# A change to a kernel

A Trainium2 kernel in Tile. Each change is traced through the code before it is run; then its result is given, and at the end why.

## The inputs

From the reference program:

~~~python
kernel_name = 'mk_adj_ffn_d1_adj_256_a23c91'
def setup_inputs(seed: int = 0):
    np.random.seed(seed)
    _w = jnp.asarray
    def _rec_inputs():
        import jax
        import jax.numpy as jnp
        _gk = jax.random.key(seed)
        x = -0.000929 + 1 * jax.random.normal(jax.random.fold_in(_gk, 1), (4096, 256), jnp.float32)
        _w = (1.0 + jnp.arange(4096, dtype=jnp.float32)) ** -0.5
        _w = _w / _w.mean()
        _pij = jnp.clip(0.0078125 * _w[:, None] * _w[None, :], 0.0, 1.0)
        _a = jax.random.uniform(jax.random.fold_in(_gk, 2), (4096, 4096)) < _pij
        adj = _a.astype(jnp.int32)
        return x, adj
    x, adj = _rec_inputs()
    def _L0_gnn_setup():
        import jax, jax.numpy as jnp
        import numpy as np
        N, IN_DIM, OUT_DIM, HEADS = (4096, 256, 256, 4)
        HEAD_DIM = OUT_DIM // HEADS
        NEG_INF = -9000000000000000.0
        LN_EPS = 1e-05
        key = jax.random.key(seed)
        ks = jax.random.split(key, 8)
        x = jax.random.normal(ks[0], (N, IN_DIM), dtype=jnp.float32)
        adj = jax.random.randint(ks[1], (N, N), 0, 2, dtype=jnp.int32)
        W = jax.random.normal(ks[2], (HEADS, IN_DIM, HEAD_DIM), dtype=jnp.float32) * (1.0 / np.sqrt(IN_DIM))
        a1 = jax.random.normal(ks[3], (HEADS, HEAD_DIM), dtype=jnp.float32) * (1.0 / np.sqrt(2 * HEAD_DIM))
        a2 = jax.random.normal(ks[4], (HEADS, HEAD_DIM), dtype=jnp.float32) * (1.0 / np.sqrt(2 * HEAD_DIM))
        Wr = jax.random.normal(ks[5], (IN_DIM, OUT_DIM), dtype=jnp.float32) * (1.0 / np.sqrt(IN_DIM))
        br = jax.random.normal(ks[6], (OUT_DIM,), dtype=jnp.float32) * 0.01
        gamma = jnp.ones((OUT_DIM,), dtype=jnp.float32)
        beta = jnp.zeros((OUT_DIM,), dtype=jnp.float32)
        return {'x': x, 'adj': adj, 'W': W, 'a1': a1, 'a2': a2, 'Wr': Wr, 'br': br, 'gamma': gamma, 'beta': beta}
    _L0_gnn_all = _L0_gnn_setup()
    _L0_gnn_in = {k: v for k, v in _L0_gnn_all.items() if k in ('W', 'a1', 'a2', 'Wr', 'br', 'gamma', 'beta', )}
    del _L0_gnn_all
    def _L0_ffn_setup():
        import jax, jax.numpy as jnp
        import numpy as np
        TOP_K = 2
        key = jax.random.key(seed)
        ks = jax.random.split(key, 4)
        B, L, D, H, E = (8, 4096, 256, 1024, 8)
        s = 0.02
        return {'x': jax.random.normal(ks[0], (B, L, D), jnp.float32), 'Wg': jax.random.normal(ks[1], (D, E), jnp.float32) * s, 'bg': jnp.zeros((E,), jnp.float32), 'W1': jax.random.normal(ks[2], (E, D, H), jnp.float32) * s, 'b1': jnp.zeros((E, H), jnp.float32), 'W2': jax.random.normal(ks[3], (E, H, D), jnp.float32) * s, 'b2': jnp.zeros((E, D), jnp.float32)}
    _L0_ffn_all = _L0_ffn_setup()
    _L0_ffn_in = {k: v for k, v in _L0_ffn_all.items() if k in ('Wg', 'bg', 'W1', 'b1', 'W2', 'b2', )}
    del _L0_ffn_all
    return {
        "x": x,
        "adj": adj,
        "L0_gnn_W": _L0_gnn_in["W"],
        "L0_gnn_a1": _L0_gnn_in["a1"],
        "L0_gnn_a2": _L0_gnn_in["a2"],
        "L0_gnn_Wr": _L0_gnn_in["Wr"],
        "L0_gnn_br": _L0_gnn_in["br"],
        "L0_gnn_gamma": _L0_gnn_in["gamma"],
        "L0_gnn_beta": _L0_gnn_in["beta"],
        "L0_ffn_Wg": _L0_ffn_in["Wg"],
        "L0_ffn_bg": _L0_ffn_in["bg"],
        "L0_ffn_W1": _L0_ffn_in["W1"],
        "L0_ffn_b1": _L0_ffn_in["b1"],
        "L0_ffn_W2": _L0_ffn_in["W2"],
        "L0_ffn_b2": _L0_ffn_in["b2"],
    }
~~~

## The kernel

This version passes the check below. Parts that the changes do not touch are left out, as marked.

~~~python
from contextlib import ExitStack
from functools import partial
import concourse.bass as bass
import concourse.tile as tile
from concourse import bass_isa, mybir
from concourse._compat import with_exitstack
from concourse.bass import ts
from concourse.masks import make_identity
F32 = mybir.dt.float32
I32 = mybir.dt.int32
BF16 = mybir.dt.bfloat16
AF = mybir.ActivationFunctionType
OP = mybir.AluOpType
AX = mybir.AxisListType
PSUM = bass.MemoryType.PSUM
P = 128
EPS = 1e-5
SLOPE = 0.2
SPREAD = 40.0
BIG = 1e30
# ... lines 21 to 27 stand in the diff
def over_partitions(vec, n):
    return bass.AP(tensor=vec.tensor, offset=vec.offset, ap=[[0, P], [1, n]])
@with_exitstack
def gat_then_moe(
    ctx: ExitStack,
    tc: tile.TileContext,
    x: bass.AP,
    adjT: bass.AP,
    W: bass.AP,
    a1: bass.AP,
    a2: bass.AP,
    Wr: bass.AP,
    br: bass.AP,
    gamma: bass.AP,
    beta: bass.AP,
    Wg: bass.AP,
    bg: bass.AP,
    W1: bass.AP,
    b1: bass.AP,
    W2: bass.AP,
    b2: bass.AP,
    out: bass.AP,
):
    nc = tc.nc
    N, D = x.shape
    H, _, K = W.shape
    E, _, F = W1.shape
    NT = N // P
    DC = D // P
    FC = F // P
    B = 512
    NB = N // B
    HB = 2
    R = HB * B
# ... lines 62 to 69 stand in the diff
    TB = B // P
    HK = H * K
    Q = 32
    const = ctx.enter_context(tc.tile_pool(name="const", bufs=1))
    small = ctx.enter_context(tc.tile_pool(name="small", bufs=3))
    arow = const.tile([2 * H, 2, K], F32)
    for side, vec in enumerate((a1, a2)):
        nc.gpsimd.dma_start(
            arow[ts(side, H)],
            bass.AP(tensor=vec.tensor, offset=vec.offset, ap=[[K, H], [0, 2], [1, K]]),
        )
    ident = const.tile([P, P], F32)
    make_identity(nc, ident)
    made = nc.cur_bb.bb.instructions[-1]
    lists = nc.dram_tensor("lists", [E * LIST, RW], F32, kind="Internal").ap()
    parts = nc.dram_tensor("parts", [NB, H, B], F32, kind="Internal").ap()
    residual = nc.dram_tensor("residual", [N, D], F32, kind="Internal").ap()
    wg = const.tile([P, DC, Q], F32)
    nc.vector.memset(wg, 0.0)
    bgb = const.tile([P, E], F32)
    def numbers(name, shape, pattern, base=0, step=0):
        t = const.tile(shape, F32, name=name)
        with tc.issue_after(made):
            nc.gpsimd.iota(
                t, pattern=pattern, base=base, channel_multiplier=step,
                allow_small_or_imprecise_dtypes=True,
            )
        return t
    order = numbers("order", [P, E], [[-1, E]], base=E)
    token = numbers("token", [P, NT], [[P, NT]], step=1)
    filled = numbers("filled", [P, E], [[LIST, E]])
    starts = numbers("starts", [P, E], [[LIST, E]])
    ahead = numbers("ahead", [P, P], [[1, P]], step=-1)
    before = const.tile([P, P], BF16)
    all1 = const.tile([P, P], BF16)
# ... lines 105 to 111 stand in the diff
        nc.vector.tensor_scalar(before, ahead, 0.0, None, op0=OP.is_gt)
        nc.vector.tensor_copy(token16, token[:, :2])
    others = const.tile([CH, E], F32)
    strayed = const.tile([P, 1], F32)
    def rows_of(mat, b):
        return mat[ts(b, B), :].rearrange("(t p) d -> p t d", p=P)
    def rstd_of(var, n, part=1.0):
        v = small.tile([P, n], F32, tag="v", name="v")
# ... lines 120 to 129 left out
    def root_steps(var, v, r, n, part=1.0, steps=3, sign=1):
        nc.vector.tensor_scalar(v, var, part, EPS, op0=OP.mult, op1=OP.add)
        yield
        nc.vector.tensor_scalar(
            r.bitcast(I32), v.bitcast(I32), -0.5, 1597463007.0, op0=OP.mult, op1=OP.add
        )
        yield
# ... lines 137 to 148 left out
        for _ in root_steps(var, v, r, n):
# ... lines 150 to 170 left out
    def forward(apart, stack):
        pools = ExitStack()
        moe = pools.enter_context(tc.tile_pool(name="moe", bufs=1))
        fin = pools.enter_context(tc.tile_pool(name="fin", bufs=1))
        ps = pools.enter_context(tc.tile_pool(name="ps", bufs=1, space=PSUM))
# ... lines 176 to 182 left out
            return fin.tile([P, TB, D], F32, tag="first", name=name, bufs=2)
# ... lines 184 to 187 left out
        def bank(shape, name):
            return ps.tile(shape, F32, tag="bank", name=name, bufs=3)
        tiny = fin.tile([P, 1], F32)
        nc.vector.memset(tiny, TINY)
        xr0 = moe.tile([CH, 2, RW], F32)
        xT0 = moe.tile([P, DC, TT], F32)
        w10 = moe.tile([P, DC, F], F32)
        b1r = moe.tile([E * FC, P], F32)
        bT = moe.tile([P, FC, E], F32)
        def turn_biases():
            pb = bank([P, E * FC], "pb")
            order_of(nc.tensor.transpose(pb, b1r, ident[: E * FC, : E * FC]))
            nc.vector.tensor_copy(bT, pb.rearrange("p (e f) -> p f e", e=E))
        plans = [moe]
        def moe_tile(name, shape, dtype=F32):
            return plans[0].tile(shape, dtype, name=name, bufs=1)
        def tables(tag, width):
            return {
                "expert": moe_tile(f"expert{tag}", [P, width]),
                "mark": moe_tile(f"mark{tag}", [P, width]),
                "own": moe_tile(f"own{tag}", [P, width, E]),
                "place": moe_tile(f"place{tag}", [P, width]),
                "rows": moe_tile(f"rows{tag}", [P, width]),
# ... lines 211 to 217 stand in the diff
            more = moe_tile(f"more{name}", [P, E, KT])
            less = moe_tile(f"less{name}", [P, E])
            nc.vector.tensor_scalar(less, n, least, None, op0=OP.subtract)
            nc.vector.tensor_tensor(
                more, less.unsqueeze(2).to_broadcast([P, E, KT]),
                steps.unsqueeze(1).to_broadcast([P, E, KT]), OP.is_gt,
            )
            tiles = moe_tile(f"tiles{name}", [P, E])
            nc.vector.tensor_reduce(tiles, more, AX.X, OP.add)
            return tiles
        def plan(t, width, n, tiles, used):
            wide = [P, width, E]
            upto, past, own, place = t["upto"], t["past"], t["own"], t["place"]
            nc.vector.tensor_copy(upto, tiles)
            for e in range(1, E):
                nc.vector.tensor_tensor(
                    upto[:, e : e + 1], upto[:, e : e + 1], upto[:, e - 1 : e], OP.add
                )
            nc.vector.tensor_tensor(
                past, upto.unsqueeze(1).to_broadcast(wide),
                num[:, :width].unsqueeze(2).to_broadcast(wide), OP.is_le,
            )
            nc.vector.tensor_reduce(t["expert"], past, AX.X, OP.add)
            nc.vector.tensor_tensor(past, past, tiles.unsqueeze(1).to_broadcast(wide), OP.mult)
            nc.vector.tensor_reduce(place, past, AX.X, OP.add)
            nc.vector.tensor_tensor(place, num[:, :width], place, OP.subtract)
            nc.vector.tensor_scalar(
                t["mark"], t["expert"], -1.0, float(E), op0=OP.mult, op1=OP.add
            )
            nc.vector.tensor_tensor(
                own, t["mark"].unsqueeze(2).to_broadcast(wide),
                order.unsqueeze(1).to_broadcast(wide), OP.is_equal,
            )
            if used is not None:
                nc.vector.tensor_tensor(
                    past, own, used.unsqueeze(1).to_broadcast(wide), OP.mult
                )
                nc.vector.tensor_reduce(t["rows"], past, AX.X, OP.add)
                nc.vector.tensor_tensor(place, place, t["rows"], OP.add)
            nc.vector.tensor_scalar(place, place, float(TT), None, op0=OP.mult)
            nc.vector.tensor_tensor(past, own, n.unsqueeze(1).to_broadcast(wide), OP.mult)
            nc.vector.tensor_reduce(t["rows"], past, AX.X, OP.add)
            nc.vector.tensor_tensor(t["rows"], t["rows"], place, OP.subtract)
            table = t["float"]
            nc.vector.tensor_scalar(table[:, 0], t["expert"], float(E - 1), None, op0=OP.min)
            nc.vector.scalar_tensor_tensor(
                table[:, 1], t["expert"], float(LIST), place, op0=OP.mult, op1=OP.add
            )
            nc.vector.tensor_scalar(
                table[:, 1], table[:, 1], filled[:, E - 1 :], None, op0=OP.min
# ... lines 268 to 274 stand in the diff
            nc.vector.tensor_tensor(took, t["upto"], tiles, OP.subtract)
            nc.vector.tensor_scalar(took, took, -1.0, float(width), op0=OP.mult, op1=OP.add)
            nc.vector.tensor_scalar(took, took, 0.0, None, op0=OP.max)
            nc.vector.tensor_tensor(took, took, tiles, OP.min)
            return took
        def plan_early():
            n = moe_tile("ne", [P, E])
            nc.vector.tensor_tensor(n, filled, starts, OP.subtract)
            tiles = whole("e", n, TT - 0.5)
            plan(early, EARLY, n, tiles, None)
            nc.vector.tensor_copy(used, taken(early, EARLY, tiles))
        def plan_mid():
            plans[0] = work
            mid.update(tables("m", MID))
            n = moe_tile("nm", [P, E])
            nc.vector.tensor_tensor(n, filled, starts, OP.subtract)
            left = moe_tile("leftm", [P, E])
            nc.vector.scalar_tensor_tensor(
                left, used, -float(TT), n, op0=OP.mult, op1=OP.add
            )
# ... lines 295 to 335 stand in the diff
                    t["past"], t["own"], others.unsqueeze(1).to_broadcast([CH, width, E]), OP.mult
                )
                nc.vector.tensor_reduce(theirs, t["past"], AX.X, OP.add)
                nc.vector.tensor_scalar(theirs, theirs, inside[:, 0:1], None, op0=OP.subtract)
                new = moe_tile(f"new{name}", [CH, width])
                nc.vector.tensor_scalar(new, t["place"], 0.0, None, op0=OP.is_equal)
                nc.vector.scalar_tensor_tensor(
                    new, t["expert"], float(E), new, op0=OP.is_lt, op1=OP.mult
                )
                nc.vector.tensor_tensor(theirs, theirs, new, OP.mult)
                nc.vector.tensor_tensor(
                    spare[:, :, :2], spare[:, :, :2],
                    theirs.unsqueeze(2).to_broadcast([CH, width, 2]), OP.add,
                )
                t["spare"] = spare
            zeros = moe_tile("zeros", [CH, WT // CH * RW])
            nc.gpsimd.memset(zeros, 0.0)
            ends = moe_tile("ends", [1, E], I32)
            nc.vector.tensor_copy(ends, filled[0:1, :])
            for e in range(E):
                end = nc.values_load(
                    ends[0:1, e : e + 1], engines=[mybir.EngineType.Pool],
                    min_val=e * LIST, max_val=e * LIST + N,
# ... lines 359 to 371 left out
        def queue(ins):
            if last[0] is not None:
                tc.add_manual_dep(
# ... lines 375 to 378 left out
                    reason="the order of the tiles in TensorE",
# ... lines 380 to 382 left out
        def order_of(ins):
            if ordered[0] or strict[0]:
                queue(ins)
            return ins.ins
        why = "the table holds nothing else"
        def entry(t, row, i, top):
            return nc.values_load(
                t["int"][0:1, row, i : i + 1], engines=[mybir.EngineType.SP],
# ... lines 391 to 407 stand in the diff
                    begun.append(nc.sync.dma_start(
                        xb[ts(a, Q), c], rows[:, here : here + Q].rearrange("(k p) d -> p k d", p=Q)
                    ))
            for ins in begun:
                for i in listed:
                    after(ins.ins, i, "rows of the tile")
        def load_first(t, i, w1):
            e = entry(t, 0, i, E - 1)
            nc.sync.dma_start(w1, W1[bass.ds(e, 1)].rearrange("o (c p) f -> p (o c) f", p=P))
        def turn_rows_of(xr, xT):
            for c in range(DC):
                pt = bank([P, TT], "pt")
                for k in range(TT // CH):
                    order_of(nc.tensor.transpose(pt[:, ts(k, CH)], xr[:, k, ts(c, P)], ident))
                if c % 2 == 0 or strict[0] or (ordered[0] and given_out):
                    nc.scalar.copy(xT[:, c, :], pt)
                else:
                    nc.vector.tensor_copy(xT[:, c, :], pt)
        given_out = []
        with ExitStack() as layer:
            gat = layer.enter_context(tc.tile_pool(name="gat", bufs=1))
# ... lines 429 to 514 left out
            acc = [
                [
                    ps.tile([P, B], F32, tag=f"acc{half}{i}", name=f"acc{half}{i}")
# ... lines 518 to 521 left out
            den = ps.tile([P, B], F32, tag="den")
# ... lines 523 to 563 left out
            def keep_turned(b, pt):
                if b in turned:
                    xT = turned[b]
                else:
                    xT = (first_large if b < 2 else large)("xT")
                    xT = xT.rearrange("p t d -> p (t d)").rearrange("p (c i) -> p c i", c=DC)
# ... lines 570 to 608 left out
            def factors(b, two, sc):
                here = slice(b * TB + two.start, b * TB + two.stop)
# ... lines 611 to 622 left out
                marks["top"] = nc.vector.tensor_scalar(
                    part.rearrange("p h t -> p t h"), sc[:, :, H:], 0.0, None, op0=OP.max
                ).ins
                nc.scalar.activation(part, part, AF.Exp, scale=SLOPE - 1.0)
                return part
            def sums_of_centred(blocks):
                po = bank([1, D], "po")
                parts = [(xb, r, t) for xb, r in blocks for t in range(TB)]
# ... lines 631 to 656 left out
            def room_turned(b):
                xT = first_large("xT").rearrange("p t d -> p (t d)")
                turned[b] = xT.rearrange("p (c i) -> p c i", c=DC)
            def first_phase(weigh, norms):
                nc.scalar.activation(warm, tiny, AF.Exp)
                first = rows_loaded(0)
# ... lines 663 to 816 left out
            def project_steps(b, apart):
                xT = turned[b]
                sc = small.tile([P, TB, 2 * H], F32, tag="sc", name="sc")
                rb = residuals("rb")
                here = slice(b * TB, (b + 1) * TB)
                cols, rows = sc[:, :, :H], sc[:, :, H:]
                if not apart:
                    nc.vector.memset(unit[:, here, :, 1], 1.0)
                for t0 in range(0, TB, 2):
# ... lines 826 to 833 left out
                    for t in pair:
                        ph = phs[t - t0]
# ... lines 836 to 851 left out
                turn = part.rearrange("p h t -> p t h")
                if apart:
                    marks["top"] = nc.vector.tensor_scalar(turn, rows, 0.0, None, op0=OP.max).ins
# ... lines 855 to 907 left out
            def rows_of_head(w, j, half, h):
                for g in range(K // Q):
                    here = h % 2 * K + g * Q
# ... lines 911 to 915 left out
            def weights_of_head(w, j, half, h):
                here = PLACE[h] * Q
# ... lines 918 to 921 left out
            def attend(w, j, halves, sums_first=None):
# ... lines 923 to 935 left out
                parts = (first_heads, other_heads)
# ... lines 937 to 945 left out
            def route_rows(b, xe):
                n = xe.shape[1]
                turned_rows = []
                for g in range(0, n, TB):
                    xT = large("xT").rearrange("p t d -> p (t d)")
# ... lines 951 to 960 left out
                for xT in turned_rows:
# ... lines 962 to 968 left out
                    lTs.append(small.tile([P, P], F32, tag="lT", name="lT", bufs=2))
# ... lines 970 to 978 left out
                full = [P, n, E]
# ... lines 980 to 994 left out
                    f = small.tile([P, n], F32, tag="first", name="first")
# ... lines 996 to 1016 left out
                on = small.tile([P, n + 1, E], BF16, tag="on", name="on", bufs=2)
# ... lines 1018 to 1041 left out
                at = small.tile([P, 2, n], I32, tag="at", name="at")
                nc.vector.tensor_copy(at, pos)
                if b == 0:
# ... lines 1045 to 1056 left out
                    po = bank([CH, E], "po")
# ... lines 1058 to 1072 left out
                    least = bank([CH, E], "least")
# ... lines 1074 to 1212 left out
            def last_block(b, u, z, given, xe):
# ... lines 1214 to 1231 left out
                ins = nc.vector.tensor_tensor(y, y, rb, OP.add).ins
# ... lines 1233 to 1241 left out
                r, _ = root_of(mv[:, :, 1], TB)
# ... lines 1243 to 1249 left out
                r, _ = root_of(mv[:, :, 1], TB)
# ... lines 1251 to 1277 left out
            if not apart:
                with tc.tile_pool(name="gen", bufs=2) as work:
                    home[0] = work
                    full = [P, H, B]
# ... lines 1282 to 1290 left out
                    for b in range(NB):
                        mine = range(b * B, (b + 1) * B)
                        rows, top = er0[:, 0], er0[:, 1]
# ... lines 1294 to 1344 left out
            else:
                with tc.tile_pool(name="sep", bufs=2) as work:
# ... lines 1347 to 1372 left out
                    def prepare_at(s):
                        for b in range(2, NB):
                            first = TB * b
# ... lines 1376 to 1388 left out
                    for a in range(NR):
# ... lines 1390 to 1409 left out
                                later = ers[(a + 1) % 2]
                                load_rows(later, (a + 1) * HB, HB, nc.scalar)
                        if a == 0:
                            mean_of_h()
                        er = later
                        if a + 1 < NR:
                            pending = finish_blocks(a)
# ... lines 1417 to 1436 stand in the diff
            nc.sync.dma_start(b2b, b2[bass.ds(e, 1)].to_broadcast([CH, D]))
            if t is early and i == 0:
                w1 = w10
            else:
                w1 = work.tile([P, DC, F], F32, tag="w1", name="w1")
                load_first(t, i, w1)
# ... lines 1443 to 1448 stand in the diff
        def prepare(job):
            t, i, known, nch = job["t"], job["i"], job["known"], job["nch"]
            spread = [P, FC, E]
            bo = work.tile(spread, F32, tag="bo", name="bo")
            nc.vector.tensor_tensor(
                bo, bTk, t["own"][:, i, :].unsqueeze(1).to_broadcast(spread), OP.mult
            )
            bias = work.tile([P, FC], F32, tag="bias", name="bias", bufs=3)
            nc.vector.tensor_reduce(bias, bo, AX.X, OP.add)
            if job["last"]:
                ids = kept.tile([CH, nch], I32, name="ids_last")
            else:
                ids = work.tile([CH, nch], I32, tag="ids", name="ids", bufs=BOTH + LAG)
            if t is early or t is mid:
                nc.vector.tensor_copy(ids, known[:, :, ID - D])
# ... lines 1464 to 1470 stand in the diff
            mark = t["mark"][:CH, i : i + 1]
            one = work.tile([CH, nch], F32, tag="one", name="one")
            nc.vector.scalar_tensor_tensor(
                one, known[:, :, FIRST - D], mark, known[:, :, W_1 - D], op0=OP.is_equal, op1=OP.mult
            )
            share = work.tile([CH, nch], F32, tag="share", name="share", bufs=BOTH + LAG)
            nc.vector.scalar_tensor_tensor(
                share, known[:, :, FIRST - D], mark, known[:, :, W_2 - D], op0=OP.not_equal, op1=OP.mult
            )
# ... lines 1480 to 1486 stand in the diff
            else:
# ... lines 1488 to 1494 stand in the diff
                nc.vector.transpose(
                    xT.rearrange("p c i -> p (c i)"), xr.rearrange("p c k q -> p (c k q)")
                )
# ... lines 1498 to 1508 stand in the diff
                        ph, job["w1"][:, c, ts(f, P)], xT[:, c, :],
                        start=(c == 0), stop=(c == DC - 1),
                    ))
                job["gelu"] = nc.scalar.activation(
                    hT[:, f, :], ph, AF.Gelu, bias=job["bias"][:, f : f + 1]
                ).ins
            return hT
        rounds, optional = [0], [False]
        held_back, last_sums = [], []
        def down(job, hT):
            w2, ids, share, nch, b2b = (job[k] for k in ("w2", "ids", "share", "nch", "b2b"))
            b2s = []
            for k in range(nch):
# ... lines 1522 to 1556 stand in the diff
        xe = rows_listed()
        b0 = (NR - 1) * HB
        begun = []
        def between(n):
            if n == 0:
                begun.append(turn_sums(ud))
            for half in range(HB):
                if n == 2 * half:
                    begun.append(last_block(
                        b0 + half, u[:, half], begun[0][:, :, :, half], given[half],
                        xe[:, ts(half, TB)],
                    ))
                if n >= 2 * half and ordered[0]:
                    if next(begun[1 + half], "end") == "end" and half == HB - 1:
# ... lines 1571 to 1585 stand in the diff
            if i in (1, 2):
                given.append(loads_of(b0 + i - 1, (residuals, large)[i - 1]))
        job = jobs[0]
        xT = turn(job)
        for i in range(len(todo)):
# ... lines 1591 to 1598 stand in the diff
                xT = turn(nxt)
            giving = down(job, hT)
            next(giving)
            if nxt:
                next(giving, None)
            between(2 * i + 1)
            job = nxt
        def held(k, top):
            return nc.values_load(
                count[0:1, k : k + 1], min_val=0, max_val=top,
                skip_runtime_bounds_check_because="no lists make more tiles",
            )
        next(giving, None)
        ffn.close()
        pools.close()
        def further():
            nonlocal work, ps
            optional[0] = True
            with (
# ... lines 1618 to 1640 stand in the diff
            for o in last_sums:
                nc.gpsimd.memset(o, 0.0)
    given = [add().ins for add in held_back]
    tc.declare_no_dep(given[1], given[0].name, reason="other rows, or nothing added")
_INS = [
    "x", "adj", "L0_gnn_W", "L0_gnn_a1", "L0_gnn_a2", "L0_gnn_Wr", "L0_gnn_br",
    "L0_gnn_gamma", "L0_gnn_beta", "L0_ffn_Wg", "L0_ffn_bg", "L0_ffn_W1", "L0_ffn_b1",
    "L0_ffn_W2", "L0_ffn_b2",
]
def kernel(**inputs):
# ... lines 1651 to 1655 left out
    for name in _INS:
# ... lines 1657 to 1659 left out
        args.append(
            nc.dram_tensor(f"in_{name}", a.shape, mybir.dt.from_np(a.dtype), kind="ExternalInput").ap()
        )
    args.append(nc.dram_tensor("out_0", inputs["x"].shape, F32, kind="ExternalOutput").ap())
# ... lines 1664 to 1667 left out
~~~

## The check

Each version is built for the chip and then run in the instruction-level simulator with its race detector on. The run must end, and the outputs must be finite and agree with the reference within bounds. A version can fail by a data race, a semaphore race, a deadlock, NaN or inf, wrong values, a read of memory that it has not written, or a refusal by the build. The simulator fills memory that was never written with NaN and refuses most reads of bytes that still belong to an earlier tile. Tile gives a tile its slot at its first write; tiles of one tag take their slots in the order in which the code first writes them, while other ready work may be reordered; a deadlock over slots is found when the kernel is built.

## Change 1, to the kernel above

~~~diff
--- before.py
+++ after.py
@@ -21,7 +21,8 @@
 TINY = 1e-27
 CH = P
 TT = 2 * CH
-WT = 3 * CH
+WT = 4 * CH
+FINAL = (16, 15, 15, 15, 13, 13, 12, 9)
 LIST = 36 * CH
 PLACE = (2, 3, 0, 1)
 ORDER = (1, 0, 2, 3)
@@ -62,8 +63,9 @@
     NR = N // R
     EARLY, BOTH = (-(-(2 * (N - k * R) - E * (TT - 1)) // TT) for k in (2, 1))
     MID = BOTH - EARLY
-    LATE = (2 * N + E * (TT - 1)) // TT - BOTH
-    SURE, SURE_WIDE = 14, 2
+    LATE = 2 * N // TT - BOTH
+    SURE = 2
+    ROOM = 10
     KT = -(-N // TT)
     LAG = 6
     W_1, W_2, ID, FIRST, RW = D, D + 1, D + 2, D + 3, D + 4
@@ -105,7 +107,7 @@
     nc.vector.memset(all1, 1.0)
     steps = numbers("steps", [P, KT], [[TT, KT]])
     num = numbers("num", [P, LATE], [[1, LATE]])
-    inside = numbers("inside", [CH, 3], [[CH, 3]], step=1)
+    inside = numbers("inside", [CH, 4], [[CH, 4]], step=1)
     across = numbers("across", [P, CH], [[1, CH]])
     token16 = const.tile([P, 2], BF16)
     def made_of_numbers():
@@ -211,7 +213,6 @@
                 "float": moe_tile(f"float{tag}", [P, 2, width]),
                 "int": moe_tile(f"int{tag}", [P, 2, width], I32),
                 "past": moe_tile(f"past{tag}", [P, width, E]),
-                "parts": 3 if tag == "w" else 2,
                 "upto": moe_tile(f"upto{tag}", [P, E]),
             }
         def whole(name, n, least):
@@ -268,7 +269,7 @@
             )
             nc.vector.tensor_copy(t["int"], table)
             return t
-        early, mid, rest, broad = tables("e", EARLY), {}, {}, {}
+        early, mid, rest, final, over = tables("e", EARLY), {}, {}, {}, {}
         used = moe_tile("used", [P, E])
         def taken(t, width, tiles):
             took = moe_tile(f"took{width}", [P, E])
@@ -295,41 +296,95 @@
             tiles = whole("m", left, TT - 0.5)
             plan(mid, MID, n, tiles, used)
             nc.vector.tensor_tensor(used, used, taken(mid, MID, tiles), OP.add)
+        def plan_final(n):
+            t = final
+            wide = [P, E, E]
+            t.update({
+                name: moe_tile(name + "f", shape) for name, shape in (
+                    ("own", wide), ("past", wide), ("expert", [P, E]), ("mark", [P, E]),
+                    ("place", [P, E]), ("rows", [P, E]), ("float", [P, 2, E]),
+                )
+            })
+            t["int"] = moe_tile("intf", [P, 2, E], I32)
+            own, past = t["own"], t["past"]
+            size, key = moe_tile("size", [P, E]), moe_tile("key", [P, E])
+            nc.vector.scalar_tensor_tensor(
+                size, used, -float(TT), n, op0=OP.mult, op1=OP.add
+            )
+            nc.vector.scalar_tensor_tensor(
+                key, size, float(E), order, op0=OP.mult, op1=OP.add
+            )
+            nc.vector.tensor_tensor(
+                past, key.unsqueeze(1).to_broadcast(wide),
+                key.unsqueeze(2).to_broadcast(wide), OP.is_gt,
+            )
+            nc.vector.tensor_reduce(key, past, AX.X, OP.add)
+            nc.vector.tensor_tensor(
+                own, key.unsqueeze(1).to_broadcast(wide),
+                num[:, :E].unsqueeze(2).to_broadcast(wide), OP.is_equal,
+            )
+            for what, into in (order, "mark"), (used, "place"), (size, "rows"):
+                nc.vector.tensor_tensor(past, own, what.unsqueeze(1).to_broadcast(wide), OP.mult)
+                nc.vector.tensor_reduce(t[into], past, AX.X, OP.add)
+            table = t["float"]
+            nc.vector.tensor_scalar(
+                t["expert"], t["mark"], -1.0, float(E), op0=OP.mult, op1=OP.add
+            )
+            nc.vector.tensor_scalar(t["place"], t["place"], float(TT), None, op0=OP.mult)
+            nc.vector.tensor_copy(table[:, 0], t["expert"])
+            nc.vector.scalar_tensor_tensor(
+                table[:, 1], t["expert"], float(LIST), t["place"], op0=OP.mult, op1=OP.add
+            )
+            nc.vector.tensor_copy(t["int"], table)
+        def plan_over():
+            t = over
+            t.update({name: final[name] for name in ("own", "mark")})
+            rows, table = moe_tile("rowso", [P, E]), moe_tile("floato", [P, 2, E])
+            spare = moe_tile("spareo", [CH, E, 2])
+            t.update(rows=rows, int=moe_tile("into", [P, 2, E], I32), spare=spare)
+            nc.vector.tensor_copy(spare, inside[:, 0:1].unsqueeze(2).to_broadcast(spare.shape))
+            nc.vector.tensor_copy(table, final["float"])
+            for i in range(E):
+                nc.vector.tensor_scalar(
+                    table[:, 1, i : i + 1], table[:, 1, i : i + 1], float(FINAL[i] * Q), None,
+                    op0=OP.add,
+                )
+                nc.vector.tensor_scalar(
+                    rows[:, i : i + 1], final["rows"][:, i : i + 1], -float(FINAL[i] * Q), None,
+                    op0=OP.add,
+                )
+            nc.vector.tensor_copy(t["int"], table)
         def plan_rest():
             plans[0] = kept
             rest.update(tables("r", LATE))
-            broad.update(tables("w", E))
             n = moe_tile("nr", [P, E])
             nc.vector.tensor_tensor(n, filled, starts, OP.subtract)
             left = moe_tile("left", [P, E])
             nc.vector.scalar_tensor_tensor(
                 left, used, -float(TT), n, op0=OP.mult, op1=OP.add
             )
-            tiles = whole("r", left, 0.0)
-            full = whole("h", left, float(CH))
-            odd = moe_tile("odd", [P, E])
-            nc.vector.tensor_tensor(odd, tiles, full, OP.subtract)
-            nc.vector.tensor_scalar(full, tiles, 2.0, None, op0=OP.is_ge)
-            nc.vector.tensor_tensor(odd, odd, full, OP.mult)
-            nc.vector.scalar_tensor_tensor(tiles, odd, -2.0, tiles, op0=OP.mult, op1=OP.add)
+            tiles = whole("r", left, TT - 0.5)
+            nc.vector.tensor_scalar(tiles, tiles, -1.0, 0.0, op0=OP.add, op1=OP.max)
             plan(rest, LATE, n, tiles, used)
             nc.vector.tensor_tensor(used, used, tiles, OP.add)
-            plan(broad, E, n, odd, used)
-            counts = moe_tile("counts", [P, 4])
+            plan_final(n)
+            counts = moe_tile("counts", [P, E + 3])
+            above = counts[:, 3:]
+            for i in range(E):
+                nc.vector.tensor_scalar(
+                    above[:, i : i + 1], final["rows"][:, i : i + 1], FINAL[i] * Q + 0.5, None,
+                    op0=OP.is_gt,
+                )
             nc.vector.tensor_copy(counts[:, 0:1], rest["upto"][:, E - 1 :])
-            nc.vector.tensor_copy(counts[:, 1:2], broad["upto"][:, E - 1 :])
-            more = moe_tile("more", [P, 3])
+            nc.vector.tensor_copy(counts[:, 2:3], strayed)
+            more = moe_tile("more", [P, 2])
             nc.vector.tensor_scalar(more[:, 0:1], counts[:, 0:1], SURE + 0.5, None, op0=OP.is_gt)
-            nc.vector.tensor_scalar(
-                more[:, 1:2], counts[:, 1:2], SURE_WIDE + 0.5, None, op0=OP.is_gt
-            )
-            nc.vector.tensor_copy(more[:, 2:3], strayed)
-            nc.vector.tensor_reduce(counts[:, 2:3], more, AX.X, OP.max)
-            nc.vector.tensor_copy(counts[:, 3:4], strayed)
+            nc.vector.tensor_reduce(more[:, 1:2], counts[:, 2:], AX.X, OP.max)
+            nc.vector.tensor_reduce(counts[:, 1:2], more, AX.X, OP.max)
             nc.vector.tensor_copy(count, counts)
-            for t, name in (rest, "r"), (broad, "w"):
+            for t, name, chunks in (rest, "r", 2), (final, "f", 4):
                 width = t["own"].shape[1]
-                spare = moe_tile(f"spare{name}", [CH, width, t["parts"]])
+                spare = moe_tile(f"spare{name}", [CH, width, chunks])
                 nc.vector.tensor_copy(spare, inside[:, 0:1].unsqueeze(2).to_broadcast(spare.shape))
                 theirs = moe_tile(f"theirs{name}", [CH, width])
                 nc.vector.tensor_tensor(
@@ -391,17 +446,22 @@
                 min_val=0, max_val=top, skip_runtime_bounds_check_because=why,
             )
         def load_rows_of(t, i, xr):
-            rows = t["parts"] * CH
+            rows = TT
             first = entry(t, 1, i, E * LIST - WT)
             ins = nc.sync.dma_start(
                 xr, lists[bass.ds(first, rows), :].rearrange("(c p) d -> p c d", p=CH)
             ).ins
             for i in listed:
                 after(ins, i, "rows of the tile")
+        def rows_of_job(t, i):
+            return FINAL[i] * Q if t is final else TT
         def load_blocks_of(t, i, xb, known):
             first = entry(t, 1, i, E * LIST - WT)
-            rows = lists[bass.ds(first, t["parts"] * CH), :]
-            begun = [nc.sync.dma_start(known, rows[:, D:].rearrange("(c p) d -> p c d", p=CH))]
+            n = known.shape[1] * CH
+            begun = [nc.sync.dma_start(
+                known, lists[bass.ds(first, n), D:].rearrange("(c p) d -> p c d", p=CH)
+            )]
+            rows = lists[bass.ds(first, rows_of_job(t, i)), :]
             for c in range(DC):
                 for a in range(P // Q):
                     here = c * P + a * Q
@@ -1417,20 +1477,29 @@
                             next(pending)
                     strict[0] = False
         kept = stack.enter_context(tc.tile_pool(name="kept", bufs=1, side="right"))
-        count = kept.tile([P, 4], I32, name="count")
+        count = kept.tile([P, E + 3], I32, name="count")
         bTk = kept.tile([P, FC, E], F32, name="bTk")
         nc.vector.tensor_copy(bTk, bT)
         ffn = ExitStack()
         work = ffn.enter_context(tc.tile_pool(name="ffn", bufs=2))
         full_rows = [xr0]
+        joined = {}
+        for quads in (1, 2):
+            to = kept.tile([P, quads * Q], F32, name=f"joined{quads}")
+            nc.vector.tensor_reduce(
+                to.rearrange("p (q m) -> p q m", m=Q),
+                ident.rearrange("p (q b m) -> p q m b", q=quads, m=Q), AX.X, OP.add,
+            )
+            joined[quads] = to
         def fetch(t, i):
-            nch = t["parts"]
+            rows = rows_of_job(t, i)
+            nch = -(-rows // CH)
             if t is early or t is mid:
                 xr = full_rows[i + EARLY * (t is mid)]
                 known = xr[:, :, D:]
             else:
-                xr = work.tile([P, DC, t["parts"] * CH // Q, Q], F32, tag="xr", name="xr")
-                known = work.tile([CH, t["parts"], RW - D], F32, tag="known", name="known")
+                xr = work.tile([P, DC, rows // Q, Q], F32, tag="xr", name="xr")
+                known = work.tile([CH, nch, RW - D], F32, tag="known", name="known")
                 load_blocks_of(t, i, xr, known)
             e = entry(t, 0, i, E - 1)
             b2b = work.tile([CH, D], F32, tag="b2b", name="b2b")
@@ -1443,6 +1512,7 @@
             w2 = work.tile([P, FC, D], F32, tag="w2", name="w2")
             nc.sync.dma_start(w2, W2[bass.ds(e, 1)].rearrange("o (c p) d -> p (o c) d", p=P))
             job = {"t": t, "i": i, "xr": xr, "known": known, "w1": w1, "w2": w2, "nch": nch, "b2b": b2b}
+            job["rows"] = rows
             job["last"] = t is rest and i == SURE - 1
             job["into"] = out[: N - R] if t is early or t is mid else out
             return job
@@ -1464,7 +1534,7 @@
             else:
                 no = work.tile([CH, nch], F32, tag="no", name="no")
                 nc.vector.scalar_tensor_tensor(
-                    no, inside[:, :nch], t["rows"][:CH, i : i + 1], t["spare"][:, i, :],
+                    no, inside[:, :nch], t["rows"][:CH, i : i + 1], t["spare"][:, i, :nch],
                     op0=OP.is_ge, op1=OP.mult,
                 )
                 nc.vector.tensor_tensor(ids, no, known[:, :, ID - D], OP.add)
@@ -1480,7 +1550,7 @@
             nc.vector.tensor_tensor(share, share, one, OP.add)
             job.update(bias=bias, ids=ids, share=share)
         def turn(job):
-            xr, nch = job["xr"], job["nch"]
+            xr = job["xr"]
             if given_out:
                 with tc.issue_after(given_out[-1]):
                     prepare(job)
@@ -1488,7 +1558,7 @@
                 prepare(job)
             if job["t"] is early and job["i"] == 0:
                 return xT0
-            xT = work.tile([P, DC, nch * CH], F32, tag="xT", name="xT")
+            xT = work.tile([P, DC, job["rows"]], F32, tag="xT", name="xT")
             if job["t"] is early or job["t"] is mid:
                 turn_rows_of(xr, xT)
             else:
@@ -1498,11 +1568,11 @@
             return xT
         turns = [0]
         def up(job, xT):
-            nch = job["nch"]
-            hT = work.tile([P, FC, nch * CH], F32, tag="hT", name="hT")
+            rows = job["rows"]
+            hT = work.tile([P, FC, rows], F32, tag="hT", name="hT", bufs=1)
             for f in range(FC):
                 tag = ("acc00", "acc10", "acc01")[turns[0] % 3]
-                ph = ps.tile([P, nch * CH], F32, tag=tag, name="ph")
+                ph = ps.tile([P, rows], F32, tag=tag, name="ph")
                 turns[0] += 1
                 for c in range(DC):
                     order_of(nc.tensor.matmul(
@@ -1522,35 +1592,69 @@
                 b2s.append(work.tile([CH, D], F32, tag="b2s", name="b2s", bufs=4 if apart else 3))
                 with tc.issue_after(job["gelu"]):
                     nc.scalar.activation(b2s[k], b2b, AF.Identity, scale=share[:, k : k + 1])
-            for k in range(nch):
+            def room():
+                rounds[0] += 1
                 if optional[0]:
-                    po = bank([CH, D], "po")
-                else:
-                    po = ps.tile([CH, D], F32, tag=("acc11", "den")[rounds[0] % 2], name="po")
-                rounds[0] += 1
+                    return bank([CH, D], "po")
+                return ps.tile([CH, D], F32, tag=("acc11", "den")[rounds[0] % 2], name="po")
+            def product(k, size):
+                po = room()
                 for f in range(FC):
                     order_of(nc.tensor.matmul(
-                        po, hT[:, f, ts(k, CH)], w2[:, f, :], start=(f == 0), stop=(f == FC - 1)
+                        po[:size], hT[:, f, k * CH : k * CH + size], w2[:, f, :],
+                        start=(f == 0), stop=(f == FC - 1),
                     ))
-                if k + 1 == nch:
-                    yield
+                return po
+            def give(k, size, po):
                 if job["last"]:
                     o = kept.tile([CH, D], F32, name=f"o_last{k}")
                     last_sums.append(o)
                 else:
                     o = work.tile([CH, D], F32, tag="o", name="o", bufs=2 * LAG - 3 if apart else 2)
                 given_out.append(nc.vector.scalar_tensor_tensor(
-                    o, po, share[:, k : k + 1], b2s[k], op0=OP.mult, op1=OP.add
+                    o[:size], po[:size], share[:size, k : k + 1], b2s[k][:size],
+                    op0=OP.mult, op1=OP.add,
                 ).ins)
                 add = partial(
                     nc.gpsimd.indirect_dma_start, job["into"],
-                    bass.IndirectOffsetOnAxis(ap=ids[:, k : k + 1], axis=0), o, None,
+                    bass.IndirectOffsetOnAxis(ap=ids[:size, k : k + 1], axis=0), o[:size], None,
                     compute_op=OP.add,
                 )
                 if job["last"]:
                     held_back.append(add)
                 else:
                     add()
+            full, some = divmod(job["rows"], CH)
+            split = some in (Q, 2 * Q)
+            chunks = [(k, CH) for k in range(full)]
+            if split:
+                quads = some // Q
+                groups = FC // (P // Q // quads)
+                po = room()
+                for n in range(groups):
+                    for g in range(P // Q):
+                        q, b = divmod(g, P // Q // quads)
+                        f = b * groups + n
+                        here = full * CH + q * Q
+                        order_of(nc.tensor.matmul(
+                            po[ts(g, Q)], hT[:, f, here : here + Q], w2[:, f, :],
+                            start=(n == 0), stop=(n == groups - 1),
+                        ))
+                pieces = work.tile([P, D], F32, tag="pieces", name="pieces", bufs=1)
+                nc.vector.tensor_copy(pieces, po)
+            elif some:
+                chunks.insert(0, (full, some))
+            for n, (k, size) in enumerate(chunks):
+                po = product(k, size)
+                if n + 1 == len(chunks):
+                    yield
+                give(k, size, po)
+                if split and n == 0:
+                    po = room()
+                    order_of(nc.tensor.matmul(
+                        po[:some], joined[quads], pieces, start=True, stop=True
+                    ))
+                    give(full, some, po)
         fresh()
         ordered[0] = True
         u, ud = sums_out()
@@ -1571,15 +1675,15 @@
                         ordered[0] = False
                         plan_rest()
         todo = [(early, i) for i in range(EARLY)] + [(mid, i) for i in range(MID)]
-        todo += [(broad, i) for i in range(SURE_WIDE)] + [(rest, i) for i in range(SURE)]
+        todo += [(final, i) for i in range(E)] + [(rest, i) for i in range(SURE)]
         plan_mid()
         jobs = [fetch(*todo[0])]
         given = []
         def load_full(i):
-            xr = work.tile([CH, 2, RW], F32, tag="early", name="early", bufs=BOTH - 2)
+            xr = work.tile([CH, 2, RW], F32, tag="early", name="early", bufs=ROOM)
             load_rows_of(*((early, i) if i < EARLY else (mid, i - EARLY)), xr)
             full_rows.append(xr)
-        for i in range(1, BOTH - 1):
+        for i in range(1, ROOM + 1):
             load_full(i)
             if i in (1, 4):
                 jobs.append(fetch(*todo[len(jobs)]))
@@ -1591,8 +1695,8 @@
             if i + 1 == len(jobs) and i + 1 < len(todo):
                 jobs.append(fetch(*todo[i + 1]))
             nxt = jobs[i + 1] if i + 1 < len(todo) else None
-            if i == 2:
-                load_full(BOTH - 1)
+            if i >= 2 and len(full_rows) < BOTH:
+                load_full(len(full_rows))
             hT = up(job, xT)
             between(2 * i)
             if nxt:
@@ -1618,23 +1722,29 @@
                 tc.tile_pool(name="more", bufs=2) as work,
                 tc.tile_pool(name="moreps", bufs=1, space=PSUM) as ps,
             ):
-                for k, t, least, top in (0, rest, SURE, LATE), (1, broad, SURE_WIDE, E):
-                    tiles = held(k, top)
-                    with ExitStack() as nest:
-                        for i in range(least, top):
-                            nest.enter_context(tc.If(tiles > i))
-                            given_out.clear()
-                            job = fetch(t, i)
-                            for _ in down(job, up(job, turn(job))):
-                                pass
+                def extra(t, i):
+                    given_out.clear()
+                    job = fetch(t, i)
+                    for _ in down(job, up(job, turn(job))):
+                        pass
+                tiles = held(0, LATE)
+                with ExitStack() as nest:
+                    for i in range(SURE, LATE):
+                        nest.enter_context(tc.If(tiles > i))
+                        extra(rest, i)
+                plans[0] = work
+                plan_over()
+                for i in range(E):
+                    with tc.If(held(3 + i, 1) > 0):
+                        extra(over, i)
         return held, further, held_back, last_sums
     held, further, held_back, last_sums = forward(True, ctx)
-    with tc.If(held(2, 1) > 0):
+    with tc.If(held(1, 1) > 0):
         further()
-        with tc.If(held(3, 1) > 0):
+        with tc.If(held(2, 1) > 0):
             with ExitStack() as again:
                 held, further, rest_of_sums, _ = forward(False, again)
-                with tc.If(held(2, 1) > 0):
+                with tc.If(held(1, 1) > 0):
                     further()
                 for add in rest_of_sums:
                     add()
~~~

### Trace

1. The hunks in order.
 - Constants: `WT` goes from 384 to 512 rows, and `FINAL` is new.
 - `LATE` goes from 22 to 15. `SURE` becomes 2 and `ROOM` 10.
 - `inside` becomes [128,4]. `parts` leaves `tables`.
 - `plan_final` and `plan_over` are new, and `plan_rest` is rewritten. `counts`/`count` become E+3 = 11 wide.
 - `load_blocks_of` and `fetch` use `rows_of_job`. Tags `xr` and `known` take varying shapes.
 - `joined` is new in `kept`. `prepare` slices `spare`.
 - `xT` takes `job["rows"]`. `hT` goes to `bufs=1`. `ph` is up to 512 columns.
 - `down` is rewritten: `room`, `product`, `give`, the split path with tag `pieces`, and a new chunk order.
 - `todo` gets 8 final jobs and 2 rest jobs. Tag `early` gets 10 slots.
 - `further` takes rest and over tiles. Indices of `held` change.

2. Sizes. N=4096, D=256, E=8, TT=256, FC=8. EARLY = ceil((4096-2040)/256) = 9, BOTH = ceil((6144-2040)/256) = 17, MID = 8, LATE = 32-17 = 15. `num` is 15 wide, and its readers take 9, 8, 15 and E=8 columns. This closes.

3. Does the row arithmetic cover all rows? 17 full tiles take 4352 of 8192 assignments, and 3840 remain. `whole("r", left, TT - 0.5)` counts full tiles, then `tiles, -1.0, 0.0, op0=OP.add, op1=OP.max` leaves one full tile plus the remainder, at most 511 rows, to the final job. The largest FINAL is 512. The smallest is 288, leaving at most 223 for an over job of 256 rows. Those go through `above` and `further`. Closed.

4. Do list reads leave the list or meet NaN? LIST = 4608 = N + 512, so `E * LIST - WT` = 36352 equals the largest filled row 7*4608+4096. A final job reads at most 512 rows from a place no greater than its count. The zero writer's tile has `WT // CH * RW` columns, so its width follows WT; the lines that issue it are partly left out. With FINAL 15, `known` takes 4*128 rows and `xr` 480, both within 512. Nothing found.

5. Do new names have writers? `final` gets own, mark, place, rows, expert, float and int in `plan_final` before the `spare` loop reads them. `more[:, 1:2]` reduces `counts[:, 2:]` after columns 2 and 3..10 are written, and `counts[:, 1:2]` is written before the copy to `count`. `plan_over` runs in `work` of `further`, before its readers. Closed.

6. Are the quadrant matmuls legal? For 416 or 288 rows, some=32 and quads=1: groups=2, and four outputs `po[ts(g, Q)]` start at partitions 0, 32, 64, 96. Each accumulates over n=0,1 with `start=(n == 0)`. The Trainium skill's PSUM page states that the start flag clears bits per bank and written quadrant, so the four open groups in one bank are independent. f = b*2+n visits 0..7 once. `joined[1]` sums identity blocks over b, so the joining product adds the four quadrants into 32 rows. `pieces` is copied to SBUF on VectorE first. Legal and correct in value.

7. Do the one-slot `hT` and the ten `early` slots stall? `down(job)` issues every reader of `hT` by its only `yield`, and `next(giving)` precedes the following `up`, so the single slot frees. Tiles 1..10 load first. At i=2 tile 11 takes tile 1's slot, last read by `turn` and `prepare` at i=0; at i=7 tile 16 takes tile 6's, turned at i=5. No cycle.

8. Is `ph` within a bank? 512 fp32 columns make 2 KiB, one bank. `xT` is 2*512*4 = 4096 bytes a slot; two slots of `xT` plus one `hT` of 16384 bytes come to 24576, against 6144+24576 = 30720 before. Space does not grow there, and the whole total cannot be formed.

9. Does `b2s` have enough slots? The unchanged line says `tag="b2s", name="b2s", bufs=4 if apart else 3`, and the loop `for k in range(nch)` writes all nch of them before any product. The widest nch was 3 (old WT tiles). Now nch=4 for FINAL 16, 15 and 13. With apart True four slots hold them. With `forward(False, again)` there are three. That second program stands under `tc.If` but is built all the same, and `todo` contains the same final jobs.

10. Does three slots for four tiles close a cycle? For 512 rows, chunks are 0,1,2,3. The activation that writes b2s[3] waits for a slot; `give(0)` reads b2s[0] and needs only `po` and an `o` slot. It can run, releases the slot, and b2s[3] follows. No cycle. For 416 rows the joined `give(3)` comes after `give(0)`, so the same holds.

11. For 480 rows: `divmod(480, 128)` gives full=3, some=96. 96 is not in `(Q, 2 * Q)`, so `chunks.insert(0, (full, some))` makes the order 3,0,1,2. The first `give` is of k=3, and it reads `b2s[k]` = b2s[3]. Slots: b2s[0], b2s[1], b2s[2] occupy all three once earlier jobs' tiles are released. b2s[3] waits for one of them to be released, which needs `give(0)`, `give(1)` or `give(2)`.

12. Can `give(0)` go ahead of `give(3)`? Its product takes the other of tags `acc11` and `den`, so PSUM permits it. But each gives into `work.tile([CH, D], F32, tag="o", ...)`, and `job["last"]` is true only for rest i=1, so final jobs use that tag. Tiles of one tag are first written in code order: `o` of chunk 3 is first written by `give(3)`, before `o` of chunk 0. Therefore `give(0)` waits for `give(3)`, `give(3)` for b2s[3], b2s[3] for a slot, and the slot for `give(0)`. The cycle is closed and does not depend on timing.

13. Could a spare slot escape it? The pool is that call's `work`, the tag has 3 slots, and b2s[0..2] are first written before b2s[3] by the same rule. An earlier job's release only supplies those three. Two `o` slots do not help, since order and not count blocks. The apart program has four `b2s` slots, so it is free of this cycle; its `further` uses nch=2.

14. Weighing. Rows, bounds, new names, quadrant products, `hT` and `early` all close. The remaining fault is in the program of `forward(False)`: the three 480-row jobs (i=1,2,3 of `final`) need four `b2s` tiles out of three slots with the fourth consumed first. It is certain on every schedule and is met when the kernel is built, whether or not the `If` is taken at run time. The forecast is a deadlock over slots found by the build.

Verdict before the run: it deadlocks (chance of passing: 14 in 100).

### Result

The version deadlocked.

~~~text
DeadlockException: Deadlock detected!
Tile b2s_25144 (needed by I-25145, InstActivation from kernel.py::1594) is waiting for a slot of tag 'b2s' (without tag= or offset=, a tile's tag is its name) of pool 'ffn' (bufs=3); all of that tag's slots are held by b2s_25138, b2s_25140, b2s_25142.
Tile b2b_25219 (needed by I-25220, InstDMACopy from kernel.py::1506) is waiting for a slot of tag 'b2b' (without tag= or offset=, a tile's tag is its name) of pool 'ffn' (bufs=2); all of that tag's slots are held by b2b_24943, b2b_25081.
Tile po_25174 (needed by I-25175, InstMatmult from kernel.py::1603) is waiting for a slot of tag 'den' of pool 'ps' (bufs=1); all of that tag's slots are held by po_25146.
Tile po_25188 (needed by I-25189, InstMatmult from kernel.py::1603) is waiting for a slot of tag 'acc11' of pool 'ps' (bufs=1); all of that tag's slots are held by po_25160.
Tile hT_25228 (needed by I-25232, InstActivation from kernel.py::1582) is waiting for a slot of tag 'hT' (without tag= or offset=, a tile's tag is its name) of pool 'ffn' (bufs=1); all of that tag's slots are held by hT_25090.
Tile ph_25241 (needed by I-25242, InstMatmult from kernel.py::1578) is waiting for a slot of tag 'acc01' of pool 'ps' (bufs=1); all of that tag's slots are held by ph_25229.
Tile ph_25245 (needed by I-25246, InstMatmult from kernel.py::1578) is waiting for a slot of tag 'acc00' of pool 'ps' (bufs=1); all of that tag's slots are held by ph_25233.
Tile ph_25249 (needed by I-25250, InstMatmult from kernel.py::1578) is waiting for a slot of tag 'acc10' of pool 'ps' (bufs=1); all of that tag's slots are held by ph_25237.
If the tiles on a line above must be live at the same time, raise bufs= for their tag or give some of them another tag.
  line 1774, in kernel: with tile.TileContext(nc) as tc:
~~~

## Trying a fix

Steps 9 and 11 to 13 found it: `b2s_25144`, written at line 1594, is chunk 3 of a 480-row job. `b2s_25138`, `b2s_25140` and `b2s_25142` are chunks 0 to 2. `po_25146` and `po_25160` hold `den` and `acc11`, products of chunks 3 and 0. Writes must follow `give` order.

~~~diff
--- before.py
+++ after.py
@@ -1588,9 +1588,4 @@
         def down(job, hT):
             w2, ids, share, nch, b2b = (job[k] for k in ("w2", "ids", "share", "nch", "b2b"))
-            b2s = []
-            for k in range(nch):
-                b2s.append(work.tile([CH, D], F32, tag="b2s", name="b2s", bufs=4 if apart else 3))
-                with tc.issue_after(job["gelu"]):
-                    nc.scalar.activation(b2s[k], b2b, AF.Identity, scale=share[:, k : k + 1])
             def room():
                 rounds[0] += 1
@@ -1607,4 +1602,7 @@
                 return po
             def give(k, size, po):
+                b2s = work.tile([CH, D], F32, tag="b2s", name="b2s", bufs=4 if apart else 3)
+                with tc.issue_after(job["gelu"]):
+                    nc.scalar.activation(b2s, b2b, AF.Identity, scale=share[:, k : k + 1])
                 if job["last"]:
                     o = kept.tile([CH, D], F32, name=f"o_last{k}")
@@ -1613,5 +1611,5 @@
                     o = work.tile([CH, D], F32, tag="o", name="o", bufs=2 * LAG - 3 if apart else 2)
                 given_out.append(nc.vector.scalar_tensor_tensor(
-                    o[:size], po[:size], share[:size, k : k + 1], b2s[k][:size],
+                    o[:size], po[:size], share[:size, k : k + 1], b2s[:size],
                     op0=OP.mult, op1=OP.add,
                 ).ins)
~~~

Each `give` now writes its own `b2s` tile and then reads it, so first writes and releases come in one order for every chunk order, the joined one included. Three slots, or even one, cannot close this cycle, and no space is added. The schedule of ScalarE may shift. The main risk is a fault that the stopped build hid: the quadrant products, or the index handling of the new final jobs. Chance of passing: 73 in 100.

The patched version passed the check.

The run confirms that the slot cycle was the fault and that the hidden risks named in the forecast did not come up in this check; the patched version was not run on a chip. The patch cures the fault for the check, with no slot added and no part of the change given up. "Writes must follow `give` order" is too strong: four slots in the `else` branch would hold all four tiles.

## Why change 1 failed

The rule that decides: Tile keeps the first writes of one tag in code order, so a job that writes all its tiles first and consumes the last of them first needs a slot for each when the consumers are themselves held in code order, as here by their first writes of tag `o`. The slots needed follow from nch and from the order of `chunks`. An `If` not taken does not help, since its body is built too.

Before the change nch was at most 3, the slot count outside `apart`, and chunks ran in order.

On a chip. The build stops while the instructions are being ordered, so no program exists and nothing reaches a chip.

The trace in hindsight. Steps 9, 11 and 12 decided it and hold. The `o` link of step 12 rests on the stated order rule; the message names no `o` tile.

Recounted and standing: LATE 15, 36352, 511 and 223 rows, nch 4 for 416, 480 and 512 rows, 24576 against 30720 bytes.

Step 4 left the issue of the zero writes to left-out lines. The patched version's pass shows, for this check, no fault from the row, bounds, quadrant and one-slot `hT` doubts of steps 3 to 8; tiles behind an `If` that was not taken were built, but their values were not tested. No second fault was named.

To carry over. When a change raises the number of pieces in a job or puts the last piece first, compare each tag's `bufs`, in every branch of its expression, with the tiles written before the first is released, and follow the order in which they are consumed.
